# A change to a kernel

A Trainium2 kernel in raw Bass. Each change is traced through the code before it is run; then its result is given, and at the end why.

## The inputs

From the reference program:

~~~python
kernel_name = 'mk_cond_seq_d4_seqx_r8_276ca5'
~~~

The reference program's inputs, by name, type and shape:

~~~text
x: float32 [2, 512, 128]
cond_1024: float32 [2, 128]
L0_cond_Wqkv: float32 [128, 384]
L0_cond_Wproj: float32 [128, 128]
L0_cond_bproj: float32 [128]
L0_cond_W1: float32 [128, 512]
L0_cond_b1: float32 [512]
L0_cond_W2: float32 [512, 128]
L0_cond_b2: float32 [128]
L0_cond_g1: float32 [128]
L0_cond_be1: float32 [128]
L0_cond_g2: float32 [128]
L0_cond_be2: float32 [128]
L0_cond_Wada: float32 [128, 768]
L0_cond_bada: float32 [768]
L1_cond_attention_weights: float32 [128, 16]
L1_cond_temperature: float32 [1, 1, 16]
L1_cond_values: float32 [128, 16, 64]
L1_cond_operator: float32 [1024, 128]
L1_cond_ff1: float32 [256, 128]
L1_cond_ff1_bias: float32 [1, 1, 128]
L1_cond_ff2: float32 [128, 128]
L1_cond_ff2_bias: float32 [1, 1, 128]
L1_cond_ln_gamma: float32 [128]
L1_cond_ln_beta: float32 [128]
L2_cond_Wc: float32 [128, 768]
L2_cond_bc: float32 [768]
L2_cond_Wq: float32 [128, 128]
L2_cond_bq: float32 [128]
L2_cond_Wk: float32 [128, 128]
L2_cond_bk: float32 [128]
L2_cond_Wv: float32 [128, 128]
L2_cond_bv: float32 [128]
L2_cond_Wo: float32 [128, 128]
L2_cond_bo: float32 [128]
L2_cond_W1: float32 [128, 512]
L2_cond_b1: float32 [512]
L2_cond_W2: float32 [512, 128]
L2_cond_b2: float32 [128]
L3_cond_W_mod: float32 [128, 768]
L3_cond_b_mod: float32 [768]
L3_cond_W_qkv: float32 [128, 3072]
L3_cond_W_out: float32 [1024, 128]
L3_cond_b_out: float32 [128]
L3_cond_W1: float32 [128, 512]
L3_cond_b1: float32 [512]
L3_cond_W2: float32 [512, 128]
L3_cond_b2: float32 [128]
~~~

## The kernel

This version passes the check below. Parts that the changes do not touch are left out, as marked.

~~~python
from contextlib import ExitStack
import concourse.bass as bass
from concourse import mybir
F32 = mybir.dt.float32
F16 = mybir.dt.float16
BF16 = mybir.dt.bfloat16
ALU = mybir.AluOpType
ACT = mybir.ActivationFunctionType
AX_X = mybir.AxisListType.X
LOG_EXP = "natural_log_exp_and_others"
P = 128
D = 128
NB = 2
T = 512
KT = T // P
H = 16
DH = D // H
GH = 4
NG = H // GH
NGRP = NB * NG
VW = 32
DW = 64
# ... lines 23 to 28 stand in the diff
    ("cond", NB), ("ada0", 6), ("ada2", 6), ("ada3", 6),
    ("g1", 1), ("g2", 1), ("be1", 1), ("be2", 1), ("bproj", 1), ("L0b1", MLP), ("L0b2", 1),
    ("ff1b", 1), ("ff2b", 1), ("gamma", 1), ("beta", 1),
    ("bq", 1), ("bk", 1), ("bv", 1), ("bo", 1), ("L2b1", MLP), ("L2b2", 1),
    ("bout", 1), ("L3b1", MLP), ("L3b2", 1),
]
COL = {}
for _name, _n in VECTORS:
    COL[_name] = sum(n for _, n in VECTORS[:len(COL)])
NCOL = sum(n for _, n in VECTORS)
def build_program(nc, a, out):
    with ExitStack() as ctx:
        def sb(name, shape, dt=F32):
            return ctx.enter_context(nc.sbuf_tensor(name, shape, dt))
        def sem(name):
            return ctx.enter_context(nc.semaphore(name))
        ident = sb("ident", [P, P])
        ident16 = sb("ident16", [P, P], F16)
        mean_mat = sb("mean_mat", [P, P])
        upper = sb("upper", [P, T])
        mask_q = sb("mask_q", [P, P], F16)
        mask_k = sb("mask_k", [P, P], F16)
# ... lines 51 to 59 left out
        w_ada = sb("w_ada", [P, 3, 6 * D])
# ... lines 61 to 72 left out
        w_pair = sb("w_pair", [P, 3, P])
# ... lines 74 to 84 left out
        xm = sb("xm", [P, NB, T])
        xc = sb("xc", [P, NB, T])
        sq = sb("sq", [P, NB, T])
        rs = sb("rs", [P, NB, T])
        hid = sb("hid", [P, NB, MLP, T])
        big = sb("big", [P, 2, GH, KT * T])
        probs = big
        pair_out = big[:, 1, :, :].rearrange("p g (u t) -> p (g u) t", t=T)
        att_out = hid.rearrange("p b m t -> p (b m) t")
        q_hi = sb("q_hi", [P, NB, T], F16)
        q_lo = sb("q_lo", [P, NB, T], F16)
        k_hi = sb("k_hi", [P, NB, T], F16)
        k_lo = sb("k_lo", [P, NB, T], F16)
        k_stack = sb("k_stack", [P, 2, T], F16)
        q_max = sb("q_max", [96, 2, T], F16)
        q_exp = sb("q_exp", [P, 2, T], F16)
        k_head = sb("k_head", [P, 2, GH, T], F16)
        v_all = sb("v_all", [P, NB, NG, KT, GH * DH])
        v_pad = sb("v_pad", [P, 2, KT, GH, VW])
        neg_max = sb("neg_max", [P, 2, KT, VW])
        r_parts = sb("r_parts", [P, NB, T], BF16)
        q_a = sb("q_a", [P, NB, 2, T], F16)
# ... lines 107 to 113 stand in the diff
        scratch = {layer: nc.dram_tensor(f"split{layer}", (2, 3, NB * P, T), F16, kind="Internal").ap()
                   for layer in (0, 2)}
        def col(name, i=0):
            return cols[:, COL[name] + i:COL[name] + i + 1]
        const_pool = sem("const_pool")
# ... lines 119 to 131 left out
        x_rows = att_out
# ... lines 133 to 142 left out
        def rows_of(name):
            src = row_sources[name]
# ... lines 145 to 164 left out
        with nc.Block() as block:
# ... lines 166 to 172 left out
            def _(pool):
# ... lines 174 to 186 left out
                ones_where(ident[:, :], [[-1, P]]).then_inc(const_pool, 1)
                ones_where(ident16[:, :], [[-1, P]]).then_inc(const_pool, 1)
# ... lines 189 to 194 left out
                ones_where(head_of[:, :, :].rearrange("p j (q r) -> p j q r", r=DH),
                           [[-DH, GH], [-VW, 4], [-1, DH]]).then_inc(const_pool, 1)
                ones_where(num_sel[:, :].rearrange("p (j r) -> p j r", r=DH), [[-VW, GH], [-1, DH]]).then_inc(const_pool, 1)
                ones_where(den_sel[:, :].rearrange("p (j r) -> p j r", r=DH), [[-VW, GH], [0, DH]],
                           base=-DH).then_inc(const_pool, 1)
                for n in range(3):
                    last = ones_where(pair_sel[:, :, :, :], [[-2, NC], [-1, 2], [0, DW]], base=-32 * n)
# ... lines 202 to 207 left out
            def _(act):
# ... lines 209 to 213 left out
                for dst, src in weights[:3]:
                    act.dma_start(dst, src).then_inc(w_loaded, 16)
                act.wait_ge(cols_ready, 1)
                c = cols[:, COL["cond"]:COL["cond"] + NB]
                nc.scalar.activation(silu[:, 0, :], c, ACT.Exp, scale=-1.0).then_inc(silu_act, 1)
# ... lines 219 to 224 stand in the diff
                nc.vector.memset(k_stack[96:P, :, :], MAXC)
                nc.vector.memset(v_pad[:, :, :, :, 0:DH], 0.0)
                nc.vector.memset(v_pad[:, :, :, :, DH:DH + 1], 1.0)
                nc.vector.memset(v_pad[:, :, :, :, DH + 1:VW], 0.0)
                nc.vector.memset(neg_max[:], 0.0)
                nc.vector.memset(neg_max3[:], 0.0)
                nc.vector.memset(r_parts[:], 0.0)
                nc.vector.memset(k_b[DW:96, :, :, :], MAXC).then_inc(const_made, 1)
                dve.wait_ge(const_made, 1)
                dve.wait_ge(const_pool, N_POOL_CONST + 1)
                for h in range(2):
                    nc.vector.tensor_scalar(k_b[DW:96, :, h, :], k_b[DW:96, :, h, :], ident[DW:96, DW + h:DW + h + 1], None,
                                            ALU.mult).then_inc(const_made, 1)
                nc.vector.tensor_copy(counts[:, :], counts_i[:, :]).then_inc(const_made, 1)
                nc.vector.reduce_sum(headmask[:, :], head_of[:, :, :], AX_X).then_inc(const_made, 1)
# ... lines 240 to 247 left out
                nc.vector.tensor_tensor(out=silu[:, 0, :], in0=silu[:, 2, :],
                                        in1=cols[:, COL["cond"]:COL["cond"] + NB], op=ALU.mult).then_inc(silu_dve, 1)
# ... lines 250 to 254 left out
                for b in range(NB):
                    nc.vector.tensor_tensor(out=mods[:, :, b], in0=ps[:, 3, 0:36].rearrange("p (c b) -> p c b", b=NB)[:, :, b],
                                            in1=ada, op=ALU.add).then_inc(mods_done, 1)
                nc.vector.tensor_tensor(out=bo2[:, :], in0=ps[:, 3, 36:37], in1=col("bo"), op=ALU.add).then_inc(mods_done, 1)
                dve.wait_ge(mods_done, 3)
                done = 3
                for layer in range(3):
                    for half in range(2):
                        sh, sc, gt = (mods[:, 6 * layer + 3 * half + i, :] for i in range(3))
                        scale, bias = ln_g[:, layer, half, :], ln_b[:, layer, half, :]
                        nc.vector.tensor_scalar_add(scale, sc, 1.0).then_inc(mods_done, 1)
# ... lines 266 to 301 left out
        ln_normed, ln_out = sem("ln_normed"), sem("ln_out")
        class LayerNorm:
            def __init__(self, k, eps_i, scale, bias, dst=None):
                self.k, self.eps_i, self.scale, self.bias, self.dst = k, eps_i, scale, bias, xm if dst is None else dst
            def count(self, b):
                return NB * self.k + b + 1
# ... lines 308 to 376 left out
        class Projections:
# ... lines 378 to 392 left out
            def act(self, act):
                for b in range(NB):
                    for i, hi in enumerate((q_hi, k_hi)):
                        act.wait_ge(self.qk_ps, 2 * b + i + 1)
                        nc.scalar.activation(hi[:, b, :], ps[:, 4 * b + i, :], ACT.Identity,
                                             bias=self.bias[i]).then_inc(self.hi_ready, 1)
                    act.wait_ge(self.v_ps, b + 1)
                    nc.scalar.copy(v_all[:, b, :, :, :].rearrange("p g k n -> p k g n"),
                                   ps[:, 4 * b + 2, :].rearrange("p (k g n) -> p k g n", k=KT, g=NG)).then_inc(self.v_ready, 1)
            def dve(self, dve):
                for b in range(NB):
                    for i, (hi, lo) in enumerate(((q_hi, q_lo), (k_hi, k_lo))):
                        dve.wait_ge(self.hi_ready, 2 * b + i + 1)
                        nc.vector.scalar_tensor_tensor(out=lo[:, b, :], in0=ps[:, 4 * b + i, :], scalar=self.bias[i],
                                                       in1=hi[:, b, :], op0=ALU.add, op1=ALU.subtract).then_inc(self.lo_ready, 1)
            def sp(self, sp):
                for b in range(NB):
                    for i, (parts, sem_) in enumerate((((q_hi, q_lo, q_hi), 0), ((k_hi, k_hi, k_lo), 1))):
                        sp.wait_ge(self.hi_ready, 2 * b + i + 1)
                        sp.wait_ge(self.lo_ready, 2 * b + i + 1)
                        for part, tile in enumerate(parts):
                            sp.dma_start(scratch[self.layer][i, part, b * P:(b + 1) * P, :], tile[:, b, :]).then_inc(self.stored, 16)
                sp.wait_ge(self.stored, 16 * 6 * NB)
        def attention8(layer, causal, scale):
            loaded = [sem(f"km_loaded{layer}_{s}") for s in range(2)]
            q_loaded = [sem(f"qe_loaded{layer}_{s}") for s in range(2)]
            k_made = sem(f"k_made{layer}")
            v_made = sem(f"v_made{layer}")
            max_ps = sem(f"max_ps{layer}")
            max_taken = sem(f"max_taken{layer}")
            max_turned = sem(f"max_turned{layer}")
            max_in = sem(f"max_in{layer}")
            score_ps = sem(f"score_ps{layer}")
            exp_done = sem(f"exp_done{layer}")
            pv_done = sem(f"pv_done{layer}")
            out_free = sem(f"out_free{layer}")
# ... lines 429 to 494 stand in the diff
                if reuse:
                    dve.wait_ge(score_ps, i * 8 - 16 + 2 * j + 2)
                nc.vector.tensor_scalar(k_head[:, s, j, :], k_stack[:, s, :], headmask[:, j:j + 1], None,
                                        ALU.mult).then_inc(k_made, 1)
            def dve_max_head(dve, i, s, j, reuse):
                if j == 0 and reuse:
                    dve.wait_ge(max_turned, i - 1)
                for t in range(KT):
                    n = 4 * j + t
# ... lines 504 to 526 stand in the diff
                    sp.dma_start(dst, src).then_inc(loaded[s], 16)
            def sp_load_exp(sp, i, s):
                src = scratch[layer][0].rearrange("a (i r) t -> i a r t", r=VW)[i]
                sp.dma_start(q_exp[0:96, s, :], src).then_inc(q_loaded[s], 16)
            with nc.Block() as block:
                @block.sync
                def _(sp):
                    def body(i, s, ahead2, ahead1, first=False):
                        if ahead2:
                            sp.wait_ge(k_made, i * GH + GH)
                            sp.wait_ge(max_ps, i * 16 + 16)
                            sp_load_max(sp, i + 2, s)
                        if ahead1:
                            if not first:
                                sp.wait_ge(score_ps, i * 8)
# ... lines 542 to 552 left out
                def _(pool):
                    def body(i, s, reuse):
                        if reuse:
                            pool.wait_ge(pv_done, i + 1)
# ... lines 557 to 561 left out
                    with pool.Fori(0, 3) as r:
# ... lines 563 to 565 left out
                def _(dve):
                    def body(i, s, uses_next, reuse_max, reuse_key, keys=True):
                        for j in range(GH):
                            dve_max_head(dve, i, s, j, reuse_max)
                            if keys:
                                dve_keys(dve, i + 1, 1 - s, uses_next, j, reuse_key)
                    for j in range(GH):
# ... lines 573 to 575 left out
                    with dve.Fori(0, 2) as r:
                        body(r * 2 + 2, 0, r + 2, True, True)
                        body(r * 2 + 3, 1, r + 3, True, True)
                    body(6, 0, 4, True, True)
                    body(7, 1, None, True, True, keys=False)
# ... lines 581 to 603 stand in the diff
                        pe_body(pe, r * 2 + 2, 0, r + 2)
                    pe_body(pe, 7, 1, 4, maxima=False)
                    pe_body(pe, 8, 0, None, maxima=False, scores=False)
        class Join8:
# ... lines 608 to 612 left out
            def pe(self, pe):
                for b in range(NB):
                    for sel, bank in ((den_sel, 1), (num_sel, 0)):
                        for g in range(NG):
                            last = nc.tensor.matmul(ps[VW * g:VW * (g + 1), 4 * b + bank, :], sel[:, :],
                                                    att_out[:, NG * b + g, :], start=True, stop=True)
# ... lines 619 to 622 left out
            def act(self, act):
                for b in range(NB):
                    act.wait_ge(self.picked, 2 * b + 1)
                    nc.scalar.activation(rs[:, b, :], ps[:, 4 * b + 1, :], ACT.Ln).then_inc(self.log, 1)
                    act.wait_ge(self.log, b + 1)
                    nc.scalar.activation(rs[:, b, :], rs[:, b, :], ACT.Exp, scale=-1.0).then_inc(self.inv, 1)
            def pool(self, pool):
                for b in range(NB):
                    nc.gpsimd.tensor_scalar(xb[:, b, :], xT[:, b, :], gate_b[:, self.index, 0, b:b + 1], None,
                                            ALU.add).then_inc(self.biased, 1)
            def dve(self, dve):
                for b in range(NB):
                    dve.wait_ge(self.picked, 2 * b + 2)
                    dve.wait_ge(self.inv, b + 1)
                    nc.vector.tensor_tensor(out=xc[:, b, :], in0=ps[:, 4 * b, :], in1=rs[:, b, :],
                                            op=ALU.mult).then_inc(self.normed, 1)
                for b in range(NB):
                    dve.wait_ge(self.proj_ps, b + 1)
                    dve.wait_ge(self.biased, b + 1)
                    nc.vector.scalar_tensor_tensor(out=xT[:, b, :], in0=ps[:, 4 * b + 2, :],
                                                   scalar=mods[:, 6 * self.index + 2, b:b + 1], in1=xb[:, b, :],
                                                   op0=ALU.mult, op1=ALU.add).then_inc(self.stream, 1)
# ... lines 645 to 791 left out
        with nc.Block() as block:
# ... lines 793 to 800 left out
            def _(pe):
# ... lines 802 to 806 left out
                for b in range(NB):
                    pe.wait_ge(ln_out, norm1.count(b))
# ... lines 809 to 827 left out
                norm2a.dve(dve)
                proj2.dve(dve)
        attention8(2, False, 1.0 / DH)
        join2 = Join8(2, 1, w_o2[:, :])
# ... lines 832 to 841 stand in the diff
            def _(pe):
                join2.pe(pe)
                norm2b.pe(pe, join2.stream)
                mlp2.pe(pe)
                norm3a.pe(pe, mlp2.stream)
            @block.scalar
            def _(act):
                act.preload_act_table_set(LOG_EXP)
                join2.act(act)
# ... lines 851 to 863 stand in the diff
        placed = [sem(f"placed{b}") for b in range(NB)]
# ... lines 865 to 1008 stand in the diff
                sp.wait_ge(score3_ps, u * 4 - 4)
            for h in range(2):
                rows = slice(DW * h, DW * (h + 1))
                for dst, src in ((q_a[0:DW, b, h, :], q_hi), (q_a[DW:P, b, h, :], q_lo), (q_b[0:DW, b, h, :], q_hi)):
                    sp.dma_start(dst, src[rows, b, :]).then_inc(placed[b], 16)
            sp.wait_ge(k3_lo, u + 1)
            for h in range(2):
                rows = slice(DW * h, DW * (h + 1))
                for dst, src in ((k_a[0:DW, b, h, :], k_hi), (k_a[DW:P, b, h, :], k_hi), (k_b[0:DW, b, h, :], k_lo)):
                    sp.dma_start(dst, src[rows, b, :]).then_inc(placed[b], 16)
# ... lines 1019 to 1043 stand in the diff
                    pe3_body(pe, c * 2, 0, c, c + 1)
                pe3_body(pe, 2 * NC - 1, 1, None, None, last=True)
# ... lines 1046 to 1070 stand in the diff
        mlp3 = Mlp(2, norm3b, "L3b1")
        y_ps, y_ready, y_stored = sem("y_ps"), sem("y_ready"), sem("y_stored")
        with nc.Block() as block:
            @block.gpsimd
            def _(pool):
                for b in range(NB):
                    nc.gpsimd.tensor_scalar(xb[:, b, :], xT[:, b, :], gate_b[:, 2, 0, b:b + 1], None, ALU.add).then_inc(biased3, 1)
                mlp3.pool(pool)
            @block.tensor
            def _(pe):
                for b in range(NB):
                    for c in range(NC):
                        last = nc.tensor.matmul(ps[:, 4 * b + 2, :], w_o3[:, c, :], pair_out[:, c * NB + b, :],
                                                start=(c == 0), stop=(c == NC - 1))
# ... lines 1085 to 1093 left out
            def _(act):
# ... lines 1095 to 1097 left out
                for b in range(NB):
                    act.wait_ge(y_ps, b + 1)
                    nc.scalar.copy(xc[:, b, :], ps[:, 4 * b + 1, :]).then_inc(y_ready, 1)
            @block.vector
            def _(dve):
                for b in range(NB):
                    dve.wait_ge(out3_ps, b + 1)
                    dve.wait_ge(biased3, b + 1)
                    nc.vector.scalar_tensor_tensor(out=xT[:, b, :], in0=ps[:, 4 * b + 2, :], scalar=mods[:, 14, b:b + 1],
                                                   in1=xb[:, b, :], op0=ALU.mult, op1=ALU.add).then_inc(stream3, 1)
# ... lines 1108 to 1130 left out
~~~

## The check

Each version is built for the chip and then run in the instruction-level simulator with its race detector on. The run must end, and the outputs must be finite and agree with the reference within bounds. A version can fail by a data race, a semaphore race, a deadlock, NaN or inf, wrong values, a read of memory that it has not written, or a refusal by the build. The simulator fills memory that was never written with NaN and refuses most reads of bytes that still belong to an earlier tile.

## Change 1, to the kernel above

~~~diff
--- before.py
+++ after.py
@@ -23,6 +23,7 @@
 NC = H * DW // P
 MLP = 4 * D // P
 NEG = -60000.0
+WSC = 256.0
 MAXC = 64.0
 LN_EPS = (1e-5, 1e-6)
 VECTORS = [
@@ -107,7 +108,14 @@
         q_b = sb("q_b", [96, NB, 2, T], F16)
         k_a = sb("k_a", [P, NB, 2, T], F16)
         k_b = sb("k_b", [96, NB, 2, T], F16)
-        v_ones = w_ada.rearrange("p l n -> p (l n)")[:, 0:NB * 2 * KT * P].rearrange("p (b h k n) -> p b h k n", b=NB, h=2, k=KT)
+        late = w_ada.rearrange("p a n -> p (a n)")
+        v_pair = late[:, 0:NB * T].rearrange("p (b k n) -> p b k n", b=NB, k=KT)
+        ones = sb("ones", [P, DW])
+        late16 = late[:, NB * T:].bitcast(F16)
+        xm_hi = late16[:, 0:NB * T].rearrange("p (b t) -> p b t", b=NB)
+        xm_lo = late16[:, NB * T:2 * NB * T].rearrange("p (b t) -> p b t", b=NB)
+        w_hi = late16[:, 2 * NB * T:2 * NB * T + 3 * P].rearrange("p (s n) -> p s n", s=3)
+        w_lo = sb("w_lo", [P, 3, P], F16)
         amax = sb("amax", [H, 2 * NB])
         neg_max3 = sb("neg_max3", [P, NB, KT, VW])
         ps = ctx.enter_context(nc.psum_tensor("ps", [P, 8, T], F32))
@@ -219,6 +227,7 @@
             @block.vector
             def _(dve):
                 nc.vector.memset(mean_mat[:], 1.0 / D)
+                nc.vector.memset(ones[:], 1.0)
                 nc.vector.memset(eps[:, 0:1], LN_EPS[0])
                 nc.vector.memset(eps[:, 1:2], LN_EPS[1])
                 nc.vector.memset(zero_col[:], 0.0)
@@ -429,66 +438,72 @@
             width = [T - P * k for k in range(KT)] if causal else [T] * KT
             start = [0, T, 2 * T, 2 * T + width[2]]
             seen = [P * (t + 1) for t in range(KT)] if causal else [T] * KT
-            def pe_max_head(pe, i, s, j, first=False):
-                pe.wait_ge(k_made, i * GH + j + 1)
-                for t in range(KT):
-                    n = 4 * j + t
-                    if not (first and n < 2):
-                        pe.wait_ge(max_taken, i * 16 + n - 1)
-                    dst = ps[:, n % 2, 0:seen[t]]
-                    last = nc.tensor.matmul(dst, q_max[:, s, t * P:(t + 1) * P], k_head[0:96, s, j, 0:seen[t]],
-                                            start=True, stop=not causal)
-                    if causal:
-                        last = nc.tensor.matmul(dst[:, t * P:(t + 1) * P], ident16[:, :], mask_q[:, :], start=False, stop=True)
-                    last.then_inc(max_ps, 1)
-            def pe_max_turn(pe, i, s, first=False):
+            def pe_maxima(pe, i, s, j, t, first=False):
+                if t == 0:
+                    pe.wait_ge(k_made, i * GH + j + 1)
+                n = 4 * j + t
+                if not (first and n < 2):
+                    pe.wait_ge(max_taken, i * 16 + n - 1)
+                dst = ps[:, n % 2, 0:seen[t]]
+                last = nc.tensor.matmul(dst, q_max[:, s, t * P:(t + 1) * P], k_head[0:96, s, j, 0:seen[t]],
+                                        start=True, stop=not causal)
+                if causal:
+                    last = nc.tensor.matmul(dst[:, t * P:(t + 1) * P], ident16[:, :], mask_q[:, :], start=False, stop=True)
+                last.then_inc(max_ps, 1)
+            def pe_turn(pe, i, s, first=False):
                 pe.wait_ge(max_taken, i * 16 + 16)
                 if not first:
                     pe.wait_ge(max_in, i)
                 for t in range(KT):
                     last = nc.tensor.transpose(ps[0:VW, 6, t * P:(t + 1) * P], neg_max[:, s, t, :], ident[:, :])
                 last.then_inc(max_turned, 1)
-            def pe_scores_head(pe, i, s, uses, j, first=False):
-                if j == 0:
+            def pe_scores(pe, i, s, uses, j, half, first=False):
+                if j == 0 and half == 0:
                     pe.wait_ge(max_in, i + 1)
                     pe.wait_ge(q_loaded[s], uses * 16)
-                for half in range(2):
-                    n = 2 * j + half
-                    if not (first and n < 2):
-                        pe.wait_ge(exp_done, i * 8 + n - 1)
-                    for k in (2 * half, 2 * half + 1):
-                        off = start[k] - start[2 * half]
-                        bank = 2 + 2 * half + off // T
-                        dst = ps[:, bank, off % T:off % T + width[k]]
-                        last = nc.tensor.matmul(dst, k_head[:, s, j, k * P:(k + 1) * P], q_exp[:, s, T - width[k]:T],
-                                                start=True, stop=not causal)
-                        if causal:
-                            last = nc.tensor.matmul(dst[:, 0:P], ident16[:, :], mask_k[:, :], start=False, stop=True)
-                    last.then_inc(score_ps, 1)
-            def pe_values(pe, i, s, ks):
-                if ks[0] == 0:
+                n = 2 * j + half
+                if not (first and n < 2):
+                    pe.wait_ge(exp_done, i * 8 + n - 1)
+                for k in (2 * half, 2 * half + 1):
+                    off = start[k] - start[2 * half]
+                    bank = 2 + 2 * half + off // T
+                    dst = ps[:, bank, off % T:off % T + width[k]]
+                    last = nc.tensor.matmul(dst, k_head[:, s, j, k * P:(k + 1) * P], q_exp[:, s, T - width[k]:T],
+                                            start=True, stop=not causal)
+                    if causal:
+                        last = nc.tensor.matmul(dst[:, 0:P], ident16[:, :], mask_k[:, :], start=False, stop=True)
+                last.then_inc(score_ps, 1)
+            def pe_values(pe, i, s, k):
+                if k == 0:
                     pe.wait_ge(exp_done, i * 8 + 8)
                     pe.wait_ge(v_made, i + 1)
                     pe.wait_ge(out_free, i + 1)
-                for k in ks:
-                    for j in range(GH):
-                        last = nc.tensor.matmul(ps[VW * j:VW * (j + 1), 7, T - width[k]:T], v_pad[:, s, k, j, :],
-                                                probs[:, s, j, start[k]:start[k] + width[k]],
-                                                start=(k == 0), stop=(k == KT - 1))
-                if ks[-1] == KT - 1:
+                for j in range(GH):
+                    last = nc.tensor.matmul(ps[VW * j:VW * (j + 1), 7, T - width[k]:T], v_pad[:, s, k, j, :],
+                                            probs[:, s, j, start[k]:start[k] + width[k]],
+                                            start=(k == 0), stop=(k == KT - 1))
+                if k == KT - 1:
                     last.then_inc(pv_done, 1)
             def pe_body(pe, i, s, uses, maxima=True, scores=True, values=True, first=False):
                 for j in range(GH):
                     if maxima:
-                        pe_max_head(pe, i + 1, 1 - s, j)
+                        pe_maxima(pe, i + 1, 1 - s, j, 0)
+                    if j == 0 and scores:
+                        pe_turn(pe, i, s, first)
+                    if j > 0 and scores:
+                        pe_scores(pe, i, s, uses, j, 0, first)
+                    if maxima:
+                        pe_maxima(pe, i + 1, 1 - s, j, 1)
+                    if values:
+                        pe_values(pe, i - 1, 1 - s, j)
+                    if j == 0 and scores:
+                        pe_scores(pe, i, s, uses, j, 0, first)
+                    if maxima:
+                        pe_maxima(pe, i + 1, 1 - s, j, 2)
                     if scores:
-                        pe_scores_head(pe, i, s, uses, j, first)
-                if values:
-                    pe_values(pe, i - 1, 1 - s, (0, 1))
-                if maxima:
-                    pe_max_turn(pe, i + 1, 1 - s)
-                if values:
-                    pe_values(pe, i - 1, 1 - s, (2, 3))
+                        pe_scores(pe, i, s, uses, j, 1, first)
+                    if maxima:
+                        pe_maxima(pe, i + 1, 1 - s, j, 3)
             def dve_keys(dve, i, s, uses, j, reuse):
                 if j == 0:
                     dve.wait_ge(loaded[s], uses * 32)
@@ -504,23 +519,22 @@
                     dve.wait_ge(max_ps, i * 16 + n + 1)
                     nc.vector.tensor_reduce(neg_max[:, s, t, DH * j:DH * j + 1], ps[:, n % 2, 0:seen[t]], AX_X, ALU.max,
                                             negate=True).then_inc(max_taken, 1)
-            def act_body(act, i, s, scores=True, maxima=True, output=True):
-                if output:
-                    act.wait_ge(pv_done, i + 1)
-                    nc.scalar.copy(att_out[:, i - 2, :], ps[:, 7, :]).then_inc(out_free, 1)
-                if scores:
-                    if not output:
-                        act.wait_ge(pv_done, 2)
-                    for j in range(GH):
-                        for half in range(2):
-                            act.wait_ge(score_ps, i * 8 + 2 * j + half + 1)
-                            n = sum(width[2 * half:2 * half + 2])
-                            src = ps[:, 2 + 2 * half:4 + 2 * half, :].rearrange("p n t -> p (n t)")[:, 0:n]
-                            at = start[2 * half]
-                            nc.scalar.activation(probs[:, s, j, at:at + n], src, ACT.Exp, scale=scale).then_inc(exp_done, 1)
-                if maxima:
-                    act.wait_ge(max_turned, i + 2)
-                    nc.scalar.mul(q_exp[96:P, 1 - s, :], ps[0:VW, 6, :], 1.0 / MAXC).then_inc(max_in, 1)
+            def act_body(act, i, s, output=True):
+                act.wait_ge(max_turned, i + 1)
+                nc.scalar.mul(q_exp[96:P, s, :], ps[0:VW, 6, :], 1.0 / MAXC).then_inc(max_in, 1)
+                act.wait_ge(pv_done, i + 1)
+                for j in range(GH):
+                    for half in range(2):
+                        if output and j == GH - 1 and half == 1:
+                            act_output(act, i - 1)
+                        act.wait_ge(score_ps, i * 8 + 2 * j + half + 1)
+                        n = sum(width[2 * half:2 * half + 2])
+                        src = ps[:, 2 + 2 * half:4 + 2 * half, :].rearrange("p n t -> p (n t)")[:, 0:n]
+                        at = start[2 * half]
+                        nc.scalar.activation(probs[:, s, j, at:at + n], src, ACT.Exp, scale=scale).then_inc(exp_done, 1)
+            def act_output(act, i):
+                act.wait_ge(pv_done, i + 3)
+                nc.scalar.copy(att_out[:, i, :], ps[:, 7, :]).then_inc(out_free, 1)
             def sp_load_max(sp, i, s):
                 for dst, kind, rows in ((k_stack[0:96, s, :], 1, 96), (q_max[:, s, :], 0, 96)):
                     src = scratch[layer][kind].rearrange("a (i r) t -> i a r t", r=VW)[i]
@@ -581,23 +595,19 @@
                 @block.scalar
                 def _(act):
                     act.preload_act_table_set(LOG_EXP)
-                    act_body(act, -1, 1, scores=False, output=False)
                     act_body(act, 0, 0, output=False)
-                    act_body(act, 1, 1, output=False)
-                    with act.Fori(0, 2) as r:
-                        for u in range(2):
-                            act_body(act, r * 2 + (u + 2), u)
-                    act_body(act, 6, 0)
-                    act_body(act, 7, 1, maxima=False)
-                    act_body(act, 8, 0, scores=False, maxima=False)
-                    act_body(act, 9, 1, scores=False, maxima=False)
+                    with act.Fori(0, 3) as r:
+                        act_body(act, r * 2 + 1, 1)
+                        act_body(act, r * 2 + 2, 0)
+                    act_body(act, 7, 1)
+                    act_output(act, 7)
                 @block.tensor
                 def _(pe):
                     pe.sem_inc(pv_done, 2)
                     pe.sem_inc(out_free, 1)
                     for j in range(GH):
-                        pe_max_head(pe, 0, 0, j, first=True)
-                    pe_max_turn(pe, 0, 0, first=True)
+                        for t in range(KT):
+                            pe_maxima(pe, 0, 0, j, t, first=True)
                     pe_body(pe, 0, 0, 1, values=False, first=True)
                     with pe.Fori(0, 3) as r:
                         pe_body(pe, r * 2 + 1, 1, r + 1)
@@ -832,10 +842,11 @@
         norm2b = adaptive_norm(4, 1, 1)
         mlp2 = Mlp(1, norm2b, "L2b1")
         norm3a = adaptive_norm(5, 2, 0)
+        xm_hi_ready, xm_lo_ready = sem("xm_hi_ready"), sem("xm_lo_ready")
         with nc.Block() as block:
             @block.gpsimd
             def _(pool):
-                nc.gpsimd.memset(v_ones[:, :, :, :, DW:P], 1.0)
+                nc.gpsimd.memset(q_b[DW:96, :, :, :], 0.0)
                 join2.pool(pool)
                 mlp2.pool(pool)
             @block.tensor
@@ -851,13 +862,22 @@
                 norm2b.act(act)
                 mlp2.act(act)
                 norm3a.act(act)
+                for b in range(NB):
+                    act.wait_ge(ln_out, norm3a.count(b))
+                    nc.scalar.copy(xm_hi[:, b, :], xm[:, b, :]).then_inc(xm_hi_ready, 1)
             @block.vector
             def _(dve):
                 join2.dve(dve)
                 norm2b.dve(dve)
                 mlp2.dve(dve)
                 norm3a.dve(dve)
+                for b in range(NB):
+                    dve.wait_ge(xm_hi_ready, b + 1)
+                    dve.wait_ge(ln_out, norm3a.count(b))
+                    nc.vector.tensor_tensor(out=xm_lo[:, b, :], in0=xm[:, b, :], in1=xm_hi[:, b, :],
+                                            op=ALU.subtract).then_inc(xm_lo_ready, 1)
         pair_loaded = sem("pair_loaded")
+        w_hi_ready, w_lo_ready = sem("w_hi_ready"), sem("w_lo_ready")
         q3_ps, q3_hi, q3_lo = sem("q3_ps"), sem("q3_hi"), sem("q3_lo")
         k3_ps, k3_hi, k3_lo = sem("k3_ps"), sem("k3_hi"), sem("k3_lo")
         v3_ps, v3_ready = sem("v3_ps"), sem("v3_ready")
@@ -865,144 +885,184 @@
         max3_ps, max3_taken = sem("max3_ps"), sem("max3_taken")
         max3_turned, max3_in = sem("max3_turned"), sem("max3_in")
         score3_ps, exp3_done = sem("score3_ps"), sem("exp3_done")
-        pv3_ps, den3_log, den3_inv, head_out = sem("pv3_ps"), sem("den3_log"), sem("den3_inv"), sem("head_out")
-        zero3 = sem("zero3")
-        inv3 = sq
+        pair3_sum, key3_sum = sem("pair3_sum"), sem("key3_sum")
+        pv3_ps, den3_ps = sem("pv3_ps"), sem("den3_ps")
+        den3_log, den3_inv, pair3_out = sem("den3_log"), sem("den3_inv"), sem("pair3_out")
+        inv3 = sq[:, 0, :]
+        half_sum = big[:, 0, 2, :].rearrange("p (h n) -> p h n", h=2)
+        key_sum = big[:, 0, 3, 0:2 * T].rearrange("p (h n) -> p h n", h=2)
         w_qkv3 = a["L3_cond_W_qkv"].rearrange("d (s c n) -> c d s n", s=3, n=P)
-        def pe3_project(pe, u, b, c, first=False):
-            pe.wait_ge(pair_loaded, c * 16 + 16)
-            if not first:
-                pe.wait_ge(max3_taken, u * 8)
-            nc.tensor.matmul(ps[:, 0, :], w_pair[:, 0, :], xm[:, b, :], start=True, stop=True).then_inc(q3_ps, 1)
-            nc.tensor.matmul(ps[:, 1, :], w_pair[:, 1, :], xm[:, b, :], start=True, stop=True).then_inc(k3_ps, 1)
+        def pe3_project(pe, u, b, c, i, first=False):
+            if i == 0:
+                pe.wait_ge(w_lo_ready, c + 1)
+                if not first:
+                    pe.wait_ge(max3_taken, u * 8)
+            for n, (w, x) in enumerate(((w_hi, xm_hi), (w_lo, xm_hi), (w_hi, xm_lo))):
+                last = nc.tensor.matmul(ps[:, i, :], w[:, i, :], x[:, b, :], start=(n == 0), stop=(n == 2))
+            last.then_inc((q3_ps, k3_ps)[i], 1)
         def pe3_values(pe, u, b):
             pe.wait_ge(q3_lo, u + 1)
             for k in range(KT):
-                last = nc.tensor.matmul(ps[:, 0, k * P:(k + 1) * P], xm[:, b, k * P:(k + 1) * P], w_pair[:, 2, :],
-                                        start=True, stop=True)
+                for n, (w, x) in enumerate(((w_hi, xm_hi), (w_lo, xm_hi), (w_hi, xm_lo))):
+                    last = nc.tensor.matmul(ps[:, 0, k * P:(k + 1) * P], x[:, b, k * P:(k + 1) * P], w[:, 2, :],
+                                            start=(n == 0), stop=(n == 2))
             last.then_inc(v3_ps, 1)
-        def pe3_maxima(pe, u, b, uses):
-            pe.wait_ge(placed[b], uses * (12 * 16))
-            pe.wait_ge(v3_ready, u + 1)
-            pe.wait_ge(k3_lo, u + 1)
-            for h in range(2):
-                for t in range(KT):
-                    n = 4 * h + t
-                    if n >= 2:
-                        pe.wait_ge(max3_taken, u * 8 + n - 1)
-                    nc.tensor.matmul(ps[:, n % 2, :], q_a[:, b, h, t * P:(t + 1) * P], k_a[:, b, h, :],
-                                     start=True, stop=True).then_inc(max3_ps, 1)
+        def pe3_maxima(pe, u, b, uses, n):
+            h, t = n // KT, n % KT
+            if n == 0:
+                pe.wait_ge(placed[b], uses * (12 * 16))
+                pe.wait_ge(v3_ready, u + 1)
+                pe.wait_ge(k3_lo, u + 1)
+            if n >= 2:
+                pe.wait_ge(max3_taken, u * 8 + n - 1)
+            nc.tensor.matmul(ps[:, n % 2, :], q_a[:, b, h, t * P:(t + 1) * P], k_a[:, b, h, :],
+                             start=True, stop=True).then_inc(max3_ps, 1)
         def pe3_turn(pe, u, b, first=False):
             pe.wait_ge(max3_taken, u * 8 + 8)
             if not first:
-                pe.wait_ge(head_out, u * 2 - 1)
+                pe.wait_ge(den3_log, u)
             for t in range(KT):
-                last = nc.tensor.transpose(ps[0:VW, 2, t * P:(t + 1) * P], neg_max3[:, b, t, :], ident[:, :])
+                last = nc.tensor.transpose(ps[0:VW, 3, t * P:(t + 1) * P], neg_max3[:, b, t, :], ident[:, :])
             last.then_inc(max3_turned, 1)
-        def pe3_scores(pe, u, b, first=False):
-            pe.wait_ge(max3_in, u + 1)
+        def pe3_scores(pe, u, b, n, first=False):
+            h, half = n // 2, n % 2
+            if n == 0:
+                pe.wait_ge(max3_in, u + 1)
+            if not (first and n < 2):
+                pe.wait_ge(exp3_done, u * 4 + n - 1)
+            for k in (2 * half, 2 * half + 1):
+                dst = ps[:, 4 + k, :]
+                nc.tensor.matmul(dst, k_a[:, b, h, k * P:(k + 1) * P], q_a[:, b, h, :], start=True, stop=False)
+                last = nc.tensor.matmul(dst, k_b[:, b, h, k * P:(k + 1) * P], q_b[:, b, h, :], start=False, stop=True)
+            last.then_inc(score3_ps, 1)
+        def pe3_outputs(pe, u, b, k, first=False):
+            if k == 0 and not first:
+                pe.wait_ge(pair3_out, u)
             for h in range(2):
-                for half in range(2):
-                    n = 2 * h + half
-                    if not (first and n < 2):
-                        pe.wait_ge(exp3_done, u * 4 + n - 1)
-                    for k in (2 * half, 2 * half + 1):
-                        dst = ps[:, 4 + k, :]
-                        nc.tensor.matmul(dst, k_a[:, b, h, k * P:(k + 1) * P], q_a[:, b, h, :], start=True, stop=False)
-                        last = nc.tensor.matmul(dst, k_b[:, b, h, k * P:(k + 1) * P], q_b[:, b, h, :], start=False, stop=True)
-                    last.then_inc(score3_ps, 1)
-        def pe3_outputs(pe, u, b, h, first=False):
-            if not first:
-                pe.wait_ge(head_out, u * 2 + h - 1)
-            pe.wait_ge(v3_ready, u + 1)
-            for k in range(KT):
                 if k % 2 == 0:
                     pe.wait_ge(exp3_done, u * 4 + 2 * h + k // 2 + 1)
-                last = nc.tensor.matmul(ps[:, 2 + h, :], v_ones[:, b, h, k, :], probs[:, 0, h, k * T:(k + 1) * T],
-                                        start=(k == 0), stop=(k == KT - 1))
-            last.then_inc(pv3_ps, 1)
+                last = nc.tensor.matmul(ps[DW * h:DW * (h + 1), 2, :], v_pair[:, b, k, DW * h:DW * (h + 1)],
+                                        probs[:, 0, h, k * T:(k + 1) * T], start=(k == 0), stop=(k == KT - 1))
+            if k == KT - 1:
+                last.then_inc(pv3_ps, 1)
+        def pe3_denominators(pe, u):
+            for h in range(2):
+                pe.wait_ge(key3_sum, u * 2 + h + 1)
+                last = nc.tensor.matmul(ps[DW * h:DW * (h + 1), 3, :], ones[:, :], key_sum[:, h, :], start=True, stop=True)
+            last.then_inc(den3_ps, 1)
         def pe3_body(pe, u, b, c_next, uses_next, first=False, last=False):
             if not last:
-                pe3_project(pe, u + 1, 1 - b, c_next)
+                pe3_project(pe, u + 1, 1 - b, c_next, 0)
             pe3_turn(pe, u, b, first)
             if not last:
+                pe3_project(pe, u + 1, 1 - b, c_next, 1)
+            pe3_scores(pe, u, b, 0, first)
+            pe3_scores(pe, u, b, 1, first)
+            if not last:
                 pe3_values(pe, u + 1, 1 - b)
-            pe.wait_ge(max3_in, u + 1)
-            pe3_scores(pe, u, b, first)
-            pe3_outputs(pe, u, b, 0, first)
-            if not last:
-                pe3_maxima(pe, u + 1, 1 - b, uses_next)
-            pe3_outputs(pe, u, b, 1, first)
+            pe3_scores(pe, u, b, 2)
+            pe3_scores(pe, u, b, 3)
+            for n in range(2 * KT):
+                if not last:
+                    pe3_maxima(pe, u + 1, 1 - b, uses_next, n)
+                if n % 2 == 0:
+                    pe3_outputs(pe, u, b, n // 2, first)
+            pe3_denominators(pe, u)
+        def act3_weights(act, c, reuse=True):
+            act.wait_ge(pair_loaded, c * 16 + 16)
+            if reuse:
+                act.wait_ge(v3_ps, c * 2)
+            nc.scalar.mul(w_hi[:, :, :], w_pair[:, :, :], WSC).then_inc(w_hi_ready, 1)
         def act3_split(act, u, b):
             act.wait_ge(q3_ps, u + 1)
-            nc.scalar.copy(q_hi[:, b, :], ps[:, 0, :]).then_inc(q3_hi, 1)
+            nc.scalar.mul(q_hi[:, b, :], ps[:, 0, :], 1.0 / WSC).then_inc(q3_hi, 1)
             act.wait_ge(k3_ps, u + 1)
-            nc.scalar.copy(k_hi[:, b, :], ps[:, 1, :]).then_inc(k3_hi, 1)
+            nc.scalar.mul(k_hi[:, b, :], ps[:, 1, :], 1.0 / WSC).then_inc(k3_hi, 1)
         def act3_values(act, u, b, reuse):
             act.wait_ge(v3_ps, u + 1)
             if reuse:
-                act.wait_ge(pv3_ps, u * 2 - 2)
-            nc.scalar.copy(v_ones[:, b, :, :, 0:DW].rearrange("p h k n -> p k h n"),
-                           ps[:, 0, :].rearrange("p (k h n) -> p k h n", k=KT, h=2)).then_inc(v3_ready, 1)
+                act.wait_ge(pv3_ps, u - 1)
+            nc.scalar.mul(v_pair[:, b, :, :].rearrange("p k n -> p (k n)"), ps[:, 0, :], 1.0 / WSC).then_inc(v3_ready, 1)
         def act3_max_in(act, u, b):
             act.wait_ge(max3_turned, u + 1)
-            act.wait_ge(zero3, 1)
             for h in range(2):
-                last = nc.scalar.mul(q_b[DW:96, b, h, :], ps[0:VW, 2, :], 1.0 / MAXC)
+                last = nc.scalar.mul(q_b[DW:96, b, h, :], ps[0:VW, 3, :], 1.0 / MAXC)
             last.then_inc(max3_in, 1)
-        def act3_exp(act, u, b, first=False):
-            for h in range(2):
-                if not first:
-                    act.wait_ge(pv3_ps, u * 2 + h - 1)
-                for half in range(2):
-                    act.wait_ge(score3_ps, u * 4 + 2 * h + half + 1)
-                    nc.scalar.activation(probs[:, 0, h, half * 2 * T:(half + 1) * 2 * T],
-                                         ps[:, 4 + 2 * half:6 + 2 * half, :].rearrange("p n t -> p (n t)"), ACT.Exp,
-                                         scale=DW ** -0.5).then_inc(exp3_done, 1)
-        def act3_inverse(act, u, h, first=False):
-            act.wait_ge(pv3_ps, u * 2 + h + 1)
+        def act3_exp(act, u, b, n, first=False):
+            h, half = n // 2, n % 2
+            if n == 0 and not first:
+                act.wait_ge(pv3_ps, u)
+            if half == 0 and not first:
+                act.wait_ge(pair3_sum, u * 2 + h - 1)
+            act.wait_ge(score3_ps, u * 4 + n + 1)
+            nc.scalar.activation(probs[:, 0, h, half * 2 * T:(half + 1) * 2 * T],
+                                 ps[:, 4 + 2 * half:6 + 2 * half, :].rearrange("p n t -> p (n t)"), ACT.Exp,
+                                 scale=DW ** -0.5).then_inc(exp3_done, 1)
+        def act3_inverse(act, u, first=False):
+            act.wait_ge(den3_ps, u + 1)
             if not first:
-                act.wait_ge(head_out, u * 2 + h - 1)
-            nc.scalar.activation(inv3[0:DW, h, :], ps[DW:P, 2 + h, :], ACT.Ln).then_inc(den3_log, 1)
-            act.wait_ge(den3_log, u * 2 + h + 1)
-            nc.scalar.activation(inv3[0:DW, h, :], inv3[0:DW, h, :], ACT.Exp, scale=-1.0).then_inc(den3_inv, 1)
-        def act3_body(act, u, b, reuse=True, first=False, last=False):
+                act.wait_ge(pair3_out, u)
+            nc.scalar.activation(inv3, ps[:, 3, :], ACT.Ln).then_inc(den3_log, 1)
+            act.wait_ge(den3_log, u + 1)
+            nc.scalar.activation(inv3, inv3, ACT.Exp, scale=-1.0).then_inc(den3_inv, 1)
+        def act3_body(act, u, b, c_next=None, reuse=True, first=False, last=False):
+            act3_max_in(act, u, b)
             if not last:
                 act3_split(act, u + 1, 1 - b)
-            act3_max_in(act, u, b)
+            act3_exp(act, u, b, 0, first)
+            act3_exp(act, u, b, 1)
             if not last:
                 act3_values(act, u + 1, 1 - b, reuse)
-            act3_exp(act, u, b, first)
-            for h in range(2):
-                act3_inverse(act, u, h, first)
+            act3_exp(act, u, b, 2, first)
+            act3_exp(act, u, b, 3)
+            if c_next is not None:
+                act3_weights(act, c_next)
+            act3_inverse(act, u, first)
+        def dve3_weights(dve, c):
+            dve.wait_ge(w_hi_ready, c + 1)
+            nc.vector.scalar_tensor_tensor(out=w_lo[:, :, :], in0=w_pair[:, :, :], scalar=WSC, in1=w_hi[:, :, :],
+                                           op0=ALU.mult, op1=ALU.subtract).then_inc(w_lo_ready, 1)
         def dve3_split(dve, u, b):
-            dve.wait_ge(q3_hi, u + 1)
-            nc.vector.tensor_tensor(out=q_lo[:, b, :], in0=ps[:, 0, :], in1=q_hi[:, b, :], op=ALU.subtract).then_inc(q3_lo, 1)
-            dve.wait_ge(k3_hi, u + 1)
-            nc.vector.tensor_tensor(out=k_lo[:, b, :], in0=ps[:, 1, :], in1=k_hi[:, b, :], op=ALU.subtract).then_inc(k3_lo, 1)
-        def dve3_maxima(dve, u, b, reuse):
-            if reuse:
+            for i, (hi, lo, hi_ready, lo_ready) in enumerate(((q_hi, q_lo, q3_hi, q3_lo), (k_hi, k_lo, k3_hi, k3_lo))):
+                dve.wait_ge(hi_ready, u + 1)
+                nc.vector.scalar_tensor_tensor(out=lo[:, b, :], in0=ps[:, i, :], scalar=1.0 / WSC, in1=hi[:, b, :],
+                                               op0=ALU.mult, op1=ALU.subtract).then_inc(lo_ready, 1)
+        def dve3_maxima(dve, u, b, n, reuse):
+            if n == 0 and reuse:
                 dve.wait_ge(max3_turned, u - 1)
-            for h in range(2):
-                for t in range(KT):
-                    n = 4 * h + t
-                    dve.wait_ge(max3_ps, u * 8 + n + 1)
-                    nc.vector.tensor_reduce(neg_max3[:, b, t, h:h + 1], ps[:, n % 2, :], AX_X, ALU.max,
-                                            negate=True).then_inc(max3_taken, 1)
-        def dve3_divide(dve, u, b, c, h):
-            dve.wait_ge(den3_inv, u * 2 + h + 1)
-            nc.vector.tensor_tensor(out=pair_out[DW * h:DW * (h + 1), c * NB + b, :], in0=ps[0:DW, 2 + h, :],
-                                    in1=inv3[0:DW, h, :], op=ALU.mult).then_inc(head_out, 1)
-        def dve3_body(dve, u, b, c, reuse=True, last=False):
+            h, t = n // KT, n % KT
+            dve.wait_ge(max3_ps, u * 8 + n + 1)
+            nc.vector.tensor_reduce(neg_max3[:, b, t, h:h + 1], ps[:, n % 2, :], AX_X, ALU.max,
+                                    negate=True).then_inc(max3_taken, 1)
+        def dve3_sum(dve, u, h, first=False):
+            dve.wait_ge(pair3_sum, u * 2 + h + 1)
+            if h == 0 and not first:
+                dve.wait_ge(den3_ps, u)
+            nc.vector.tensor_tensor(out=key_sum[:, h, :], in0=half_sum[:, h, 0:T], in1=half_sum[:, h, T:2 * T],
+                                    op=ALU.add).then_inc(key3_sum, 1)
+        def dve3_divide(dve, u, b, c):
+            dve.wait_ge(den3_inv, u + 1)
+            nc.vector.tensor_tensor(out=pair_out[:, c * NB + b, :], in0=ps[:, 2, :], in1=inv3,
+                                    op=ALU.mult).then_inc(pair3_out, 1)
+        def dve3_body(dve, u, b, c, c_next=None, reuse=True, first=False, last=False):
             if not last:
                 dve3_split(dve, u + 1, 1 - b)
-            if not last:
-                dve3_divide(dve, u, b, c, 0)
-                dve3_maxima(dve, u + 1, 1 - b, reuse)
-                dve3_divide(dve, u, b, c, 1)
-            else:
-                dve3_divide(dve, u, b, c, 0)
-                dve3_divide(dve, u, b, c, 1)
+            for n in range(2 * KT):
+                if not last:
+                    dve3_maxima(dve, u + 1, 1 - b, n, reuse)
+                if n == 2:
+                    dve3_sum(dve, u, 0, first)
+            dve3_sum(dve, u, 1)
+            if c_next is not None:
+                dve3_weights(dve, c_next)
+            dve3_divide(dve, u, b, c)
+        def pool3_body(pool, u, first=False):
+            for h in range(2):
+                pool.wait_ge(exp3_done, u * 4 + 2 * h + 2)
+                if not first:
+                    pool.wait_ge(key3_sum, u * 2 + h - 1)
+                nc.gpsimd.tensor_tensor(out=half_sum[:, h, :], in0=probs[:, 0, h, 0:2 * T], in1=probs[:, 0, h, 2 * T:4 * T],
+                                        op=ALU.add).then_inc(pair3_sum, 1)
         def sp3_place(sp, u, b, reuse):
             sp.wait_ge(q3_lo, u + 1)
             if reuse:
@@ -1019,25 +1079,32 @@
         with nc.Block() as block:
             @block.sync
             def _(sp):
-                def load_pair(c, reuse):
-                    if reuse:
-                        sp.wait_ge(v3_ps, c * 2)
+                def load_pair(c):
                     sp.dma_start(w_pair[:, :, :], w_qkv3[c]).then_inc(pair_loaded, 16)
-                load_pair(0, False)
+                load_pair(0)
                 sp3_place(sp, 0, 0, False)
+                sp.wait_ge(w_lo_ready, 1)
+                load_pair(1)
                 sp3_place(sp, 1, 1, False)
-                with sp.Fori(1, NC) as c:
-                    load_pair(c, True)
+                with sp.Fori(1, NC - 1) as c:
                     sp3_place(sp, c * 2, 0, True)
+                    sp.wait_ge(w_lo_ready, c + 1)
+                    load_pair(c + 1)
                     sp3_place(sp, c * 2 + 1, 1, True)
+                sp3_place(sp, 2 * NC - 2, 0, True)
+                sp3_place(sp, 2 * NC - 1, 1, True)
             @block.gpsimd
             def _(pool):
-                nc.gpsimd.memset(q_b[DW:96, :, :, :], 0.0).then_inc(zero3, 1)
+                pool3_body(pool, 0, first=True)
+                with pool.Fori(1, 2 * NC) as u:
+                    pool3_body(pool, u)
             @block.tensor
             def _(pe):
-                pe3_project(pe, 0, 0, 0, first=True)
+                for i in range(2):
+                    pe3_project(pe, 0, 0, 0, i, first=True)
                 pe3_values(pe, 0, 0)
-                pe3_maxima(pe, 0, 0, 1)
+                for n in range(2 * KT):
+                    pe3_maxima(pe, 0, 0, 1, n)
                 pe3_body(pe, 0, 0, 0, 1, first=True)
                 with pe.Fori(1, NC) as c:
                     pe3_body(pe, c * 2 - 1, 1, c, c + 1)
@@ -1046,25 +1113,32 @@
             @block.scalar
             def _(act):
                 act.preload_act_table_set(LOG_EXP)
+                act3_weights(act, 0, reuse=False)
                 act3_split(act, 0, 0)
                 act3_values(act, 0, 0, False)
-                act3_body(act, 0, 0, reuse=False, first=True)
+                act3_body(act, 0, 0, c_next=1, reuse=False, first=True)
                 act3_body(act, 1, 1)
-                act3_body(act, 2, 0)
-                with act.Fori(2, NC) as c:
+                act3_body(act, 2, 0, c_next=2)
+                with act.Fori(2, NC - 1) as c:
                     act3_body(act, c * 2 - 1, 1)
-                    act3_body(act, c * 2, 0)
+                    act3_body(act, c * 2, 0, c_next=c + 1)
+                act3_body(act, 2 * NC - 3, 1)
+                act3_body(act, 2 * NC - 2, 0)
                 act3_body(act, 2 * NC - 1, 1, last=True)
             @block.vector
             def _(dve):
+                dve3_weights(dve, 0)
                 dve3_split(dve, 0, 0)
-                dve3_maxima(dve, 0, 0, False)
-                dve3_body(dve, 0, 0, 0, reuse=False)
+                for n in range(2 * KT):
+                    dve3_maxima(dve, 0, 0, n, False)
+                dve3_body(dve, 0, 0, 0, c_next=1, reuse=False, first=True)
                 dve3_body(dve, 1, 1, 0)
-                dve3_body(dve, 2, 0, 1)
-                with dve.Fori(2, NC) as c:
+                dve3_body(dve, 2, 0, 1, c_next=2)
+                with dve.Fori(2, NC - 1) as c:
                     dve3_body(dve, c * 2 - 1, 1, c - 1)
-                    dve3_body(dve, c * 2, 0, c)
+                    dve3_body(dve, c * 2, 0, c, c_next=c + 1)
+                dve3_body(dve, 2 * NC - 3, 1, NC - 2)
+                dve3_body(dve, 2 * NC - 2, 0, NC - 1)
                 dve3_body(dve, 2 * NC - 1, 1, NC - 1, last=True)
         out3_ps, biased3, stream3 = sem("out3_ps"), sem("biased3"), sem("stream3")
         norm3b = adaptive_norm(6, 2, 1)
~~~

### Trace

1. Hunks in order.
- `WSC = 256.0` is added.
- `v_pair`, `xm_hi`, `xm_lo`, `w_hi` become views of `w_ada`; `ones` and `w_lo` are new tensors.
- `ones` gets a memset.
- `attention8` PE: maxima, scores, values interleaved, the turn moved into its own group's body (banks 0/1, 2-5, 6, 7).
- `act_body`/`act_output`: new waits on `max_turned` and `pv_done`.
- ACT and PE drivers are re-counted.
- The `q_b[DW:96]` memset moves one block earlier; `zero3` goes.
- `xm_hi`/`xm_lo` are written after `norm3a`.
- Layer 3: split fp16 projections, outputs in bank 2, turn and denominators in bank 3, `half_sum`/`key_sum` in `big`.
- SP, Pool, PE, ACT, DVE drivers follow, with `NC` = 8.

2. Views. `w_ada` holds 3·768 = 2304 fp32 per partition. `v_pair` takes 0:1024; `late16` has 2560 halves: `xm_hi` 0:1024, `xm_lo` 1024:2048, `w_hi` 2048:2432, disjoint and in bounds. `probs[:, 0, 0:2]`, `half_sum` (`big[:, 0, 2]`), `key_sum` (`big[:, 0, 3]`) and `pair_out` (`big[:, 1]`) do not overlap. Growth is 1 KiB; the SBUF and semaphore totals lie in left-out lines.

3. First writers. `xm_hi` follows `act.wait_ge(ln_out, ...)`, `xm_lo` follows `xm_hi_ready`; both, `ones` and the `q_b` memset sit in earlier blocks than their readers on PE. `act3_max_in` rewrites all of `q_b[DW:96, b, h]` before the scores read it. Pool touches only SBUF; each DVE operation has at most one PSUM input.

4. `attention8`, turn. `pe_turn(i)` waits `max_taken` ≥ 16i+16 and `max_in` ≥ i, so bank 6 has been read for group i−1. ACT writes `q_exp[96:P, s]` after `max_turned` ≥ i+1; could the scores of group i−2 still read it? They precede the turn on PE, and the Trainium skill, "PSUM — Partial Sum Buffer", states that matmuls start and complete in program order. DVE refills `neg_max[:, s]` only after `max_turned` ≥ i−1.

5. `pv_done` and `out_free`. `pv_done` starts at 2 and is g+3 after values of group g; `out_free` starts at 1 and is g+2 after `act_output(g)`. ACT body i waits `pv_done` ≥ i+1, meaning values(i−2), the last reader of `probs[:, s]`. At i=0 the wait is 1, which only the opening `sem_inc(pv_done, 2)` can meet first; i=1 waits 2, i=4 waits 5. `act_output(i-1)` waits i+2, values(i−1). `pe_values(g)` waits `out_free` ≥ g+1, output(g−1), so bank 7 is not rewritten under the copy. At the end values(7) needs 8, given in ACT body 7, and `act_output(act, 7)` waits 10, which values(7) reaches.

6. A cycle in `attention8`? At j=3 PE issues values k=3 before scores half 1; scores(3,0) waits `exp_done` ≥ 8i+5 and scores(3,1) ≥ 8i+6, both made before ACT reaches `act_output`. Values k=0 in body i needs all exps of i−1, from ACT body i−1. `dve_keys(i+1, j)` waits for scores(i−1, j), issued in PE body i−1 before maxima t=3 of head j, which DVE consumes just before. The first maxima of i+1 needs `k_made` ≥ 4i+5, made early in DVE body i. Every wait points backwards.

7. Layer 3 weights. Chunk c is split in ACT body 2c−2: body 0→1, body 2→2, loop c=2..6 gives body 4→3 up to body 12→7. `act3_weights` waits `pair_loaded` ≥ 16c+16 and `v3_ps` ≥ 2c, values(2c−1), the last PE reader of chunk c−1. `w_lo` follows through `w_hi_ready`. DVE's read of the old `w_hi` precedes `w_lo_ready` ≥ c, which SP waits for before `load_pair(c)`; that wait also covers both reads of `w_pair`, and leaves one load in flight on `pair_loaded`. Loads run 0, 1, then 2..7. `pe3_project` for units 2c and 2c+1 waits c+1.

8. Banks 0 and 1. Project i=0 of unit u+1 waits `max3_taken` ≥ 8(u+1), freeing both banks. ACT reads bank 0, DVE follows on `q3_hi`, `pe3_values` waits `q3_lo`. Maxima n=0 waits `v3_ready` and `k3_lo`. The four three-matmul groups in bank 0 run one after another, so each `start` clears bits of finished groups only.

9. Banks 2 and 3. `pe3_outputs` keeps two groups open in bank 2, on partitions 0:64 and 64:128; the same skill page makes groups in different quadrants independent. The dropped `v3_ready` wait: `pe3_maxima(u, n=0)` waited u+1 earlier on PE, so `v_pair[:, b]` is ready. k=0 waits `pair3_out` ≥ u. `act3_values(u)` waits `pv3_ps` ≥ u−1, outputs(u−2): u=2 waits 1. In bank 3 the turn waits `den3_log` ≥ u; the denominators come after scores n=0 waited `max3_in` ≥ u+1. The divide waits `den3_inv`, which follows `den3_ps`, raised after the outputs; `Ln` into `inv3` waits `pair3_out` ≥ u.

10. Sums. Pool head h waits `exp3_done` ≥ 4u+2h+2 and `key3_sum` ≥ 2u+h−1 (u=1, h=0: 1, the DVE read of unit 0). `act3_exp` overwrites `probs` after `pv3_ps` ≥ u and `pair3_sum` ≥ 2u+h−1. `dve3_sum` waits 2u+h+1, and `den3_ps` ≥ u at h=0, which also stands before the h=1 write. At u=15 Pool reaches 32 and PE waits `key3_sum` 31 and 32.

11. A cycle in layer 3? ACT's split needs `k3_ps`, issued after the turn and before scores 0. `pe3_values` needs DVE's split, which follows divide(u−1) from ACT body u−1. Maxima n=0 needs `placed`, whose SP step waits `score3_ps` ≥ 4u, already met. `load_pair(c+1)` follows place(2c), which needs only DVE body 2c−1, and ACT wants it late in body 2c. DVE's sum at n=2 needs exp 1 only; outputs k=0 needs exp 2, whose `pair3_sum` ≥ 2u comes from unit u−1. Nothing waits forwards.

12. Values. The three products give 256·w·x less the lo·lo term, about 2⁻²² relative; `1.0 / WSC` is applied to q, k (both parts) and v. `ones` [128, 64] against `key_sum` sums the four key tiles over all partitions onto each head's 64 rows, the denominator that the ones columns gave before.

13. Weighing. No unordered access, cycle or wrong index came out. The riskiest new accesses are the `w_hi` rewrite, closed by `act.wait_ge(v3_ps, c * 2)`, and the shared bank 3, closed by `pe.wait_ge(den3_log, u)`. The residual risks are the wait for 1 against an increment of 2 in step 5 and totals that cannot be formed. The version is expected to pass.

Verdict before the run: it passes the check (chance of passing: 74 in 100).

### Result

The version failed with a data race.

~~~text
RaceCondition: Serialization hazard (Pool instruction with Q7 core 0 writing SBUF partitions 64-79 then Pool instruction with Q7 core 4 writing SBUF partitions 64-79): the earlier instruction is Pool instruction #47 and engine Pool is only synchronized with Pool instructions through #46 when the current instruction issues; two Q7 cores both reading, or both writing, the same 16 SBUF partitions at the same time can corrupt data and hang the Pool engine (seen on trn2 hardware). Make the Pool engine wait for the earlier instruction's completion before it issues the current one.
Earlier instruction:
I-3378 :  PL Memset out=[dt.float16@q_b_set+131072:[[2048, 32], [1, 2048]]] mode=Const constant=0 
Current instruction:
I-3379 :  PL TensorScalarPtr out=[dt.float32@xb_set:[[1024, 128], [1, 512]]] in=[dt.float32@xT_set:[[1024, 128], [1, 512]], dt.float32@gate_b_set+4:[[12, 128], [1, 1]]] op0=AluOpType.add reverse0=False op1=AluOpType.bypass reverse1=False apply_transpose=False is_tensor_scalar_addr=False is_scalar_tensor_tensor=False is_tensor_tensor_scan=False negate_second_output=False  update:S[att_biased2]++1
~~~

## Trying a fix

The message names two consecutive Pool writes. The earlier, #47, is `nc.gpsimd.memset(q_b[DW:96, :, :, :], 0.0)`: 32 partitions from 64, so Q7 core 0 writes 64-79 and core 1 writes 80-95. The current one is the first `tensor_scalar` of `join2.pool(pool)`: 128 partitions of `xb` from 0, where core 4 writes 64-79. Pool is synchronized only through #46, so cores 0 and 4 can write the same partitions together. Different tensors do not help. The change set this off by moving the memset in front of `join2.pool`; before, it stood alone in its block. A repair can wait for the memset on Pool or take it off Pool. DVE needs no further semaphore, has no Q7 cores, and keeps the memset in this earlier block. The Pool additions in `pool3_body` and the later block all span 128 partitions from 0, without this slip.

~~~diff
--- before.py
+++ after.py
@@ -847,5 +847,4 @@
             @block.gpsimd
             def _(pool):
-                nc.gpsimd.memset(q_b[DW:96, :, :, :], 0.0)
                 join2.pool(pool)
                 mlp2.pool(pool)
@@ -868,4 +867,5 @@
             @block.vector
             def _(dve):
+                nc.vector.memset(q_b[DW:96, :, :, :], 0.0)
                 join2.dve(dve)
                 norm2b.dve(dve)
~~~

With the memset gone from Pool, `join2.pool` again starts the block, and #46 and everything before it was already synchronized. DVE zeroes the same rows before `join2.dve`, whose later increments follow it, and ACT rewrites them only in the next block. No semaphore or space is added. The remaining risk is a second fault in the rewritten layer 3, whose waits the first message may have hidden; the traced order there looks sound. Chance of passing: 80 in 100.

The patched version passed the check.

The run confirms that taking the memset off Pool removes the race and that the rest of change 1 passes the check; it was not run on a chip. One sentence before that run needs correcting: `join2.pool` does not start the block "again", since before change 1 the `v_ones` memset stood in front of it. The bodies of `mlp2.pool` and `mlp3.pool` are left out, so that their Pool instructions do not meet the same hazard rests on the run alone. The patch cures the fault, since no Pool write on a shifted partition range now stands unwaited before `join2.pool`. It gives up Pool as the engine of this memset and puts the work in front of `join2.dve` on the DVE queue.

## Why change 1 failed

The rule that decides the case comes from the message: two Q7 cores must not both read, or both write, the same 16 partitions at once, even in different tensors. The cores are counted from the start partition of the operand, which is why core 0 serves 64-79 in the memset and core 4 serves them in the addition. The Trainium skill, "GPSIMD Engine Reference", adds that consecutive Pool instructions are no barrier between cores.

Before the change, the `v_ones` memset at this spot spanned 128 partitions from 0 like its successor, so the same cores wrote the same partitions.

The zeros are not needed at all: `act3_max_in` writes all of `q_b[DW:96, b, h, :]` before `pe3_scores` passes `pe.wait_ge(max3_in, u + 1)`.

The message reports corruption and hangs seen on trn2.

The trace in hindsight. Step 3 stopped short. Its statements "the `q_b` memset sit in earlier blocks than their readers" and "Pool touches only SBUF" are true, but it checked the memset against its readers, and not against other Pool writes to the same partitions. No step looked at the neighbour on the Pool queue.

The diff showed a 32-partition memset starting at `DW` = 64, replacing a 128-partition one, directly above `join2.pool(pool)`, whose printed body opens with no wait. Step 3 even noted that `act3_max_in` rewrites those rows, which makes the memset redundant.

Step 13's "No unordered access" is therefore false, and its list of the riskiest new accesses leaves out the memset. The first residual risk it names, `act.wait_ge(pv_done, i + 1)` waiting for 1 against `pe.sem_inc(pv_done, 2)`, also stands in the patched version, which passed, and was not the fault.

To carry over. When a Pool instruction is added, moved or given another partition range, check it against the Pool instructions before and after it in its block that neither a completion wait on Pool nor an explicit drain separates from it. If both write, or both read, some of the same partitions through different Q7 cores, as when their operands start at different partitions, and neither a wait nor an explicit drain on Pool lies between them, expect the checker to report a race, even if the tensors differ.
